# A change to a kernel

A Trainium2 kernel in raw Bass. Each change is traced through the code before it is run; then its result is given, and at the end why.

## The inputs

The reference program's inputs, by name, type and shape:

~~~text
L0_attn_hidden_states: float32 [4, 2048, 256]
L0_attn_in_proj_w: float32 [1024, 256]
L0_attn_conv_w: float32 [512, 4]
L0_attn_conv_b: float32 [512]
L0_attn_x_proj_w: float32 [96, 512]
L0_attn_dt_proj_w: float32 [512, 64]
L0_attn_dt_proj_b: float32 [512]
L0_attn_A_log: float32 [512, 16]
L0_attn_D_param: float32 [512]
L0_attn_out_proj_w: float32 [256, 512]
L0_ffn_wqkv: float32 [2, 256, 1536]
L0_ffn_q_scale: float32 [2, 64]
L0_ffn_k_scale: float32 [2, 64]
L0_ffn_wo: float32 [2, 512, 256]
L0_ffn_ln_g: float32 [2, 256]
L0_ffn_ln_b: float32 [2, 256]
L0_ffn_w1: float32 [2, 256, 1364]
L0_ffn_b1: float32 [2, 1364]
L0_ffn_w2: float32 [2, 682, 256]
L0_ffn_b2: float32 [2, 256]
L1_attn_Wq: float32 [256, 256]
L1_attn_bq: float32 [256]
L1_attn_Wk: float32 [256, 256]
L1_attn_bk: float32 [256]
L1_attn_Wv: float32 [256, 256]
L1_attn_bv: float32 [256]
L1_attn_gamma: float32 [256]
L1_attn_beta: float32 [256]
L1_ffn_gate_w: float32 [64, 256]
L1_ffn_gate_b: float32 [64]
L1_ffn_w1: float32 [64, 176, 256]
L1_ffn_w2: float32 [64, 256, 176]
L1_ffn_w3: float32 [64, 176, 256]
L1_ffn_ws1: float32 [352, 256]
L1_ffn_ws2: float32 [256, 352]
L1_ffn_ws3: float32 [352, 256]
~~~

## The kernel

This version passes the check below. Parts that the changes do not touch are left out, as marked.

~~~python
from contextlib import ExitStack
import numpy as np
import concourse.bass as bass
from concourse import mybir
from concourse.alu_op_type import AluOpType as ALU
F32 = mybir.dt.float32
BF16 = mybir.dt.bfloat16
I32 = mybir.dt.int32
ACT = mybir.ActivationFunctionType
AX = mybir.AxisListType
P = 128
B, L, D = 4, 2048, 256
T = B * L
NT = T // P
WPB = L // P
CH = 512
CT = CH // P
NC = T // CH
# ... lines 19 to 23 left out
HID = int(D * 4 * 2 / 3)
# ... lines 25 to 30 left out
SLOTS = 70
NS = 5
DI, NST, WC, R = 512, 16, 4, 64
Q = DI // P
CPB = L // CH
# ... lines 36 to 46 left out
BJ = -(-HID // NJ)
# ... lines 48 to 54 left out
def program(nc, A, out, book):
# ... lines 56 to 65 left out
    def rows(stage, slot, n, shift=0):
        at = (stage * SLOTS + slot) * P + shift
        return xs[at:at + n, :]
# ... lines 69 to 91 left out
    def sb(name, shape, dt=F32):
        return ctx.enter_context(nc.sbuf_tensor(name + tag, shape, dt))
    def ps(name, cols):
        return ctx.enter_context(nc.psum_tensor(name + tag, [P, cols], F32))
    def sem(name):
        return nc.alloc_semaphore(name + tag)
    return sb, ps, sem
def setup(nc, ctx, A, rows, tabs, ident, identb, mhalf, zrow):
    sb, ps, sem = allocators(nc, ctx)
# ... lines 101 to 104 left out
        sem(n) for n in ("id0", "zrow", "tab_load", "ltab", "zeros", "tabs"))
    s_id1 = sem("id1")
    with nc.Block() as block:
        @block.gpsimd
        def _(pool):
            pool.memset(zrow[:], 0.0).then_inc(s_zrow, 1)
            pool.memset(mhalf[:], -0.5)
            pool.memset(ident[:], 0.0)
            pool.memset(identb[:], 0.0).then_inc(s_id0, 1)
            pool.wait_ge(s_id0, 1)
            for m in (ident, identb):
                pool.affine_select(out=m[:], in_=m[:], compare_op=ALU.not_equal, fill=1.0, base=0,
                                   pattern=[[-1, P]], channel_multiplier=1).then_inc(s_id1, 1)
        @block.vector
        def _(dve):
            dve.wait_ge(s_load, 16 * (1 + 6 * NL))
            for l in range(NL):
                dve.tensor_tensor(out=ltab[:, l], in0=base[:], in1=fac[:, l:l + 1, :].to_broadcast([P, WPB, 4 * DK]),
                                  op=ALU.mult).then_inc(s_ltab, 1)
        @block.sync
        def _(sp):
            sp.dma_start(base[:], A["c_rotary"].rearrange("w p c -> p w c")).then_inc(s_load, 16)
            for l in range(NL):
                for q, nm in enumerate(("L0_ffn_q_scale", "L0_ffn_k_scale")):
                    s = A[nm][l:l + 1, :]
                    o = 2 * q * DK
                    for dst, src in ((o, s), (o + DK, s[:, HK:DK]), (o + DK + HK, s[:, 0:HK])):
                        n = src.shape[1]
                        sp.dma_start(fac[:, l, dst:dst + n], src.to_broadcast([P, n])).then_inc(s_load, 16)
            sp.wait_ge(s_zrow, 1)
            for s in range(NS - 1):
                for b in range(B):
                    sp.dma_start(rows(s, tile_slot(b * WPB), 1, -1), zrow[0:1, :]).then_inc(s_zeros, 16)
            for l in range(NL):
                sp.wait_ge(s_ltab, l + 1)
                sp.dma_start(tabs[l * L:(l + 1) * L, :].rearrange("(w p) c -> p w c", p=P),
                             ltab[:, l]).then_inc(s_tabs, 16)
            sp.wait_ge(s_zeros, 16 * (NS - 1) * B)
            sp.wait_ge(s_tabs, 16 * NL)
def mamba(nc, ctx, A, rows, x_in, ssm_out, ident, mhalf):
    sb, ps, sem = allocators(nc, ctx)
    NG, BANKS, STEPS = 4, 4, Q * 4
    TILES = STEPS * 4
    dl_d = nc.dram_tensor("delta_rows", [2, DI, CH], F32).ap()
    du_d = nc.dram_tensor("drive_rows", [2, DI, CH], F32).ap()
    bc_d = nc.dram_tensor("bc_rows", [2, 2 * NST, CH], F32).ap()
    w_in = sb("w_in", [P, DH, 2 * DI])
    w_xp = sb("w_xp", [P, Q, R + 2 * NST])
    w_dt = sb("w_dt", [R, DI])
    w_out = sb("w_out", [P, Q, D])
    cw = sb("cw", [P, Q, WC])
    cb, dtb, dpar = (sb(n, [P, Q]) for n in ("cb", "dtb", "dpar"))
    am = sb("am", [P, Q, 4, NG])
    skipw = sb("skipw", [P, Q, P])
    taps = sb("taps", [P, Q, WC, P])
    fold = sb("fold", [P, 32])
    one = sb("one", [P, 1])
    xin = sb("xin", [P, CT, D])
    nst, nmv, nrs, nnb = sb("nst", [P, CT, 6]), sb("nmv", [P, CT, 2]), sb("nrs", [P, CT]), sb("nnb", [P, CT])
    xT = sb("mxT", [P, DH, CH])
# ... lines 165 to 174 stand in the diff
    p_acc = ps("p_acc", CH)
    p_f = [ps(f"p_f{k}", CH) for k in range(3)]
    s_win, s_w, s_x, s_sxn, s_st, s_bw = (sem("m_" + n) for n in ("win", "weights", "x", "sxn", "st", "bw"))
    s_rep, s_bcr = ([sem(f"m_{n}{k}") for k in range(2)] for n in ("rep", "bcr"))
    s_dw = [sem(f"m_dw{q}") for q in range(Q)]
    s_one, s_aexp, s_aneg, s_skipw, s_fold, s_taps = (
        sem("m_" + n) for n in ("one", "aexp", "aneg", "skipw", "fold", "taps"))
    s_nst, s_nmv, s_nva, s_nrs, s_nnb, s_nrm = (sem("m_" + n) for n in ("nst", "nmv", "nva", "nrs", "nnb", "nrm"))
    s_tr, s_inx, s_inz, s_xp, s_dt, s_ac, s_op = (sem("m_" + n) for n in ("tr", "inx", "inz", "xp", "dt", "ac", "op"))
# ... lines 184 to 193 stand in the diff
            def turn(f):
                pe.wait_ge(s_nrm, f + 1)
                for h, k in ((0, 2), (1, 0)):
                    if f > 0:
                        pe.wait_ge(s_zr, 4 * (f - 1) + 2 + h)
                    for j in range(CT):
                        ins = pe.transpose(p_f[k][:, j * P:(j + 1) * P], xin[:, j, h * P:(h + 1) * P], ident[:])
                ins.then_inc(s_tr, 1)
            def project(k, o, done):
                for h in range(DH):
                    ins = pe.matmul(p_f[k][:], w_in[:, h, o:o + P], xT[:, h], start=(h == 0), stop=(h == DH - 1))
                ins.then_inc(done, 1)
            def in_x(f, q):
                if q == 0:
                    pe.wait_ge(s_xT, f + 1)
                    if f > 0:
                        pe.wait_ge(s_zr, 4 * f)
                elif q == 3:
                    pe.wait_ge(s_xr, 4 * f + 1)
                project((q + 1) % 3, q * P, s_inx)
            def convolve(f, q):
                if q < 3:
                    pe.wait_ge(s_xr, 4 * f + q + 2)
                else:
                    pe.wait_ge(s_u, 4 * f + 1)
                for i in range(WC):
                    ins = pe.matmul(p_f[(q + 2) % 3][:], taps[:, q, i], xr[:, q, i:i + CH], start=(i == 0),
                                    stop=(i == WC - 1))
                ins.then_inc(s_cv, 1)
# ... lines 223 to 229 stand in the diff
                    pe.wait_ge(s_xd, f + 1)
                elif q == 3:
                    pe.wait_ge(s_rl, 4 * f + 1)
                pe.matmul(p_f[(q + 1) % 3][:], w_dt[:, q * P:(q + 1) * P], xd[0:R, :], start=True,
                          stop=True).then_inc(s_dt, 1)
            def out_proj(e, j):
                half = j // 2
                if j == 0:
                    pe.wait_ge(s_yz, 4 * e + 4)
                if j % 2 == 0:
                    if e + 2 < NC:
                        pe.wait_ge(s_rl, 4 * (e + 2) + 2 + half)
                    elif e + 2 == NC:
                        pe.wait_ge(s_zr, 4 * (NC - 1) + 2 + half)
                    else:
                        pe.wait_ge(s_so, 2 * e)
                for q in range(Q):
                    ins = pe.matmul(p_f[2 - 2 * half][:, (j % 2) * D:(j % 2 + 1) * D],
                                    sz[e % 2][:, q, j * P:(j + 1) * P], w_out[:, q, :], start=(q == 0), stop=(q == Q - 1))
                ins.then_inc(s_op, 1)
            def in_z(f, q):
                if q == 0:
                    pe.wait_ge(s_rl, 4 * f + 4)
                elif q == 3:
                    pe.wait_ge(s_zr, 4 * f + 1)
                elif f > 1:
                    pe.wait_ge(s_so, 2 * (f - 2) + q)
                else:
                    pe.wait_ge(s_rl, 4 * f + 1 + q)
                project((q + 1) % 3, DI + q * P, s_inz)
            def front(c, n):
                if n in (8, 9, 10, 11) and c > 0:
                    out_proj(c - 1, n - 8)
                f = c + 2 if n > 13 else c + 1
                if f < 0 or f >= NC:
                    return
                if n == 0:
                    in_x(f, 2)
                    in_x(f, 3)
                elif n in (1, 2, 3, 4):
                    convolve(f, n - 1)
                elif n == 5:
                    x_proj(f)
                elif n in (6, 7):
                    dt_proj(f, 2 * n - 12)
                    dt_proj(f, 2 * n - 11)
                elif n in (11, 12):
                    in_z(f, n - 11)
                elif n == 13:
                    in_z(f, 2)
                    in_z(f, 3)
                elif n == 14:
                    turn(f)
                elif n == 15:
                    in_x(f, 0)
                    in_x(f, 1)
            def add_states(c, q, g):
                s = (c * Q + q) * NG + g
# ... lines 288 to 295 stand in the diff
                ins.then_inc(s_ac, 1)
            pe.wait_ge(s_win, 16)
            for c in (-2, -1):
                if c == -1:
                    pe.wait_ge(s_w, 16 * WLOADS)
                    pe.wait_ge(s_taps, 1)
                for n in range(STEPS):
                    front(c, n)
            pe.wait_ge(s_skipw, 1)
            pe.wait_ge(s_fold, 1)
            for c in range(NC):
                for n in range(STEPS):
                    front(c, n)
                    add_states(c, n // NG, n % NG)
            for j in range(4):
                out_proj(NC - 1, j)
        @block.scalar
        def _(act):
            def norm(f):
                act.wait_ge(s_nnb, f + 1)
                for j in range(CT):
                    ins = act.activation(xin[:, j], xin[:, j], ACT.Identity, bias=nnb[:, j:j + 1],
                                         scale=nrs[:, j:j + 1])
                ins.then_inc(s_nrm, 1)
            def turn(f):
                if f > 0:
                    act.wait_ge(s_inz, 4 * f)
                act.wait_ge(s_tr, f + 1)
                act.activation(xT[:, 0], p_f[2][:], ACT.Copy)
                act.activation(xT[:, 1], p_f[0][:], ACT.Copy).then_inc(s_xT, 1)
            def in_x(f, q):
                if q == 0:
                    act.wait_ge(s_carry, f + 1)
                act.wait_ge(s_inx, 4 * f + q + 1)
                act.activation(xr[:, q, WC - 1:], p_f[(q + 1) % 3][:], ACT.Copy).then_inc(s_xr, 1)
            def in_z(f, q):
                if q == 0 and f > 1:
                    act.wait_ge(s_op, 4 * (f - 1))
# ... lines 334 to 345 stand in the diff
                act.activation(sz[c % 2][:], sz[c % 2][:], ACT.Silu).then_inc(s_sz, 1)
                act.preload_act_table_set("natural_log_exp_and_others")
            def x_proj(f):
                if f > 0:
                    act.wait_ge(s_dt, 4 * f)
                    act.wait_ge(s_bw, 16 * f)
                act.wait_ge(s_xp, f + 1)
                act.activation(xd[:], p_f[0][0:96, :], ACT.Copy).then_inc(s_xd, 1)
            def dt_proj(f, q):
                if f > 0:
                    act.wait_ge(s_dw[q], 32 * f)
                act.wait_ge(s_dt, 4 * f + q + 1)
                act.activation(ee[:, q], p_f[(q + 1) % 3][:], ACT.Abs, bias=dtb[:, q:q + 1])
                act.activation(dl[:, q], p_f[(q + 1) % 3][:], ACT.Relu, bias=dtb[:, q:q + 1]).then_inc(s_rl, 1)
            def softplus(f, half):
                m, e = 2 * f + half + 1, ee[:, 2 * half:2 * half + 2]
                act.wait_ge(s_rl, 4 * f + 2 * half + 2)
                act.activation(e, e, ACT.Exp, scale=-1.0).then_inc(s_ea, 1)
                act.wait_ge(s_ea, m)
                act.activation(e, e, ACT.Ln, bias=one[:]).then_inc(s_ln, 1)
            def out_proj(e, half):
                if half == 0 and e > 0:
                    act.wait_ge(s_st, 16 * e)
                act.wait_ge(s_op, 4 * e + 2 * half + 2)
                act.activation(so[:, 2 * half:2 * half + 2].rearrange("p j d -> p (j d)"), p_f[2 - 2 * half][:],
                               ACT.Copy).then_inc(s_so, 1)
            def front(c, n):
                if n == 2 and c >= 0:
                    silu_z(c)
                if n in (10, 12) and c > 0:
                    out_proj(c - 1, (n - 10) // 2)
                if n == 13 and c + 2 < NC:
                    norm(c + 2)
                f = c + 2 if n > 14 else c + 1
                if f < 0 or f >= NC:
                    return
                if n in (0, 1):
                    in_x(f, 2 * n)
                    in_x(f, 2 * n + 1)
                elif n in (3, 5):
                    silu_u(f, (n - 3) // 2)
                elif n == 6:
                    x_proj(f)
                elif n == 7:
                    dt_proj(f, 0)
                    dt_proj(f, 1)
                elif n == 8:
                    softplus(f, 0)
                    dt_proj(f, 2)
                elif n == 9:
                    dt_proj(f, 3)
                elif n == 10:
                    softplus(f, 1)
                elif n in (12, 13):
                    in_z(f, n - 12)
                elif n == 14:
                    in_z(f, 2)
                    in_z(f, 3)
# ... lines 404 to 413 stand in the diff
                if g == 0:
                    act.wait_ge(s_rep[use % 2], 128 * (use // 2 + 1))
                for j in range(4):
                    i = (use * NG + g) * 4 + j
                    if i >= BANKS:
                        save_last(i - BANKS)
                    act.activation(p_h[:, (i % BANKS) * CH:(i % BANKS + 1) * CH], dlrep[use % 2][:, j], ACT.Exp,
                                   scale=am[:, q, j, g:g + 1]).then_inc(s_ex, 1)
            for n in range(STEPS):
                front(-2, n)
            act.wait_ge(s_w, 16 * WLOADS)
            act.wait_ge(s_one, 1)
            for n in range(STEPS):
                front(-1, n)
                if n == 6:
                    act.activation(am[:], am[:], ACT.Exp).then_inc(s_aexp, 1)
            act.wait_ge(s_aneg, 1)
            for c in range(NC):
                for n in range(STEPS):
                    decay(c, n // NG, n % NG)
                    front(c, n)
            out_proj(NC - 1, 0)
            out_proj(NC - 1, 1)
        @block.vector
        def _(dve):
            def stats(c):
                dve.wait_ge(s_x, 16 * (c + 1))
                for j in range(CT):
                    ins = dve.bn_stats(nst[:, j], xin[:, j])
                ins.then_inc(s_nst, 1)
                dve.wait_ge(s_nst, c + 1)
                for j in range(CT):
                    ins = dve.bn_aggr(nmv[:, j], nst[:, j])
                ins.then_inc(s_nmv, 1)
                dve.wait_ge(s_nmv, c + 1)
                dve.tensor_scalar(nnb[:], nmv[:, :, 0], -1.0, None, ALU.mult)
                dve.tensor_scalar(nrs[:], nmv[:, :, 1], 1e-5, None, ALU.add).then_inc(s_nva, 1)
            def scan(i):
# ... lines 452 to 470 stand in the diff
                                  in1=crep[c % 2][:, s % NG], op=ALU.mult).then_inc(s_hc, 1)
            def gate(c, q):
                dve.wait_ge(s_sz, c + 1)
                dve.wait_ge(s_ac, (c * Q + q + 1) * NG)
                dve.tensor_tensor(out=sz[c % 2][:, q], in0=p_acc[:], in1=sz[c % 2][:, q], op=ALU.mult).then_inc(s_yz, 1)
            dve.memset(one[:], 1.0).then_inc(s_one, 1)
            stats(0)
            dve.wait_ge(s_w, 16 * WLOADS)
            for q in range(Q):
                for i in range(WC):
                    ins = dve.tensor_scalar(taps[:, q, i], ident[:], cw[:, q, i:i + 1], None, ALU.mult)
            ins.then_inc(s_taps, 1)
            stats(1)
            dve.tensor_reduce(fold[:], ident[:].rearrange("p (a m) -> p m a", a=4), AX.X, ALU.add).then_inc(s_fold, 1)
            for q in range(Q):
                ins = dve.tensor_scalar(skipw[:, q], ident[:], dpar[:, q:q + 1], None, ALU.mult)
            ins.then_inc(s_skipw, 1)
            dve.wait_ge(s_aexp, 1)
            dve.tensor_scalar(am[:], am[:], -1.0, None, ALU.mult).then_inc(s_aneg, 1)
            scan(0)
            for c in range(NC):
                for n in range(STEPS):
                    for j in range(4):
# ... lines 494 to 500 stand in the diff
                    if n == 5 and c + 2 < NC:
                        stats(c + 2)
            gate(NC - 1, Q - 1)
        @block.gpsimd
        def _(pool):
            def rstd(c):
                pool.wait_ge(s_nva, c + 1)
                pool.tensor_tensor(out=nrs[:], in0=nrs[:], in1=mhalf[:, 0:CT], op=ALU.pow).then_inc(s_nrs, 1)
                pool.wait_ge(s_nrs, c + 1)
                pool.tensor_tensor(out=nnb[:], in0=nnb[:], in1=nrs[:], op=ALU.mult).then_inc(s_nnb, 1)
            def carry(f):
                if f > 0:
                    pool.wait_ge(s_cv, 4 * f)
                if f % CPB == 0:
                    pool.memset(xr[:, :, 0:WC - 1], 0.0).then_inc(s_carry, 1)
# ... lines 516 to 526 stand in the diff
                if g == 0:
                    pool.wait_ge(s_rep[use % 2], 128 * (use // 2 + 1))
                if g == 0 and q == 0:
                    pool.wait_ge(s_bcr[c % 2], 128 * (c // 2 + 1))
                if s > 1:
                    pool.wait_ge(s_sc, 4 * (s - 1))
                pool.tensor_tensor(out=db[s % 2][:], in0=durep[use % 2][:],
                                   in1=brep[c % 2][:, g:g + 1, :].to_broadcast([P, 4, CH]),
                                   op=ALU.mult).then_inc(s_db, 1)
            carry(0)
            rstd(0)
            rstd(1)
# ... lines 539 to 552 stand in the diff
                if c > 0:
                    sp.wait_ge(s_tr, c)
                    sp.wait_ge(s_sxn, 16 * c)
                sp.dma_start(xin[:], tiles(x_in[c * CH:(c + 1) * CH, :])).then_inc(s_x, 16)
            def store_xn(c):
                sp.wait_ge(s_nrm, c + 1)
                sp.dma_start(tiles(rows(0, chunk_slot(c), CH)), xin[:]).then_inc(s_sxn, 16)
            def store_out(e):
                sp.wait_ge(s_so, 2 * e + 2)
                sp.dma_start(tiles(ssm_out[(e + 1) * CH:(e + 2) * CH, :]), so[:]).then_inc(s_st, 16)
            def spread_bc(f):
                k = f % 2
                sp.wait_ge(s_xd, f + 1)
# ... lines 566 to 572 stand in the diff
                        sp.dma_start(dst[32 * a:32 * a + 32].rearrange("p g t -> p (g t)"),
                                     bc_d[k, o + 4 * a:o + 4 * a + 4, :].rearrange("g t -> (g t)").unsqueeze(0)
                                     .to_broadcast([32, NG * CH])).then_inc(s_bcr[k], 16)
            def store_delta(f, q):
                sp.wait_ge(s_sp, 4 * f + q + 1)
                sp.dma_start(dl_d[f % 2, q * P:(q + 1) * P, :], dl[:, q]).then_inc(s_dw[q], 16)
                sp.wait_ge(s_du, 4 * f + q + 1)
                sp.dma_start(du_d[f % 2, q * P:(q + 1) * P, :], du[:, q]).then_inc(s_dw[q], 16)
            def spread_delta(c, q):
                use = c * Q + q
                if use > 1:
                    sp.wait_ge(s_ex, 16 * (use - 1))
                    sp.wait_ge(s_db, NG * (use - 1))
                sp.wait_ge(s_dw[q], 32 * (c + 1))
                for dst, src in ((dlrep, dl_d), (durep, du_d)):
                    for a in range(4):
                        sp.dma_start(dst[use % 2][32 * a:32 * a + 32], src[c % 2, q * P:(q + 1) * P, :].rearrange(
                            "(j p) t -> p j t", p=32)).then_inc(s_rep[use % 2], 16)
            load_x(0)
            sp.dma_start(w_in[:], A["L0_attn_in_proj_w"].rearrange("(c p) n -> p c n", p=P)).then_inc(s_win, 16)
            sp.dma_start(cw[:], A["L0_attn_conv_w"].rearrange("(q p) n -> p q n", p=P)).then_inc(s_w, 16)
            for dst, nm in ((cb, "L0_attn_conv_b"), (dtb, "L0_attn_dt_proj_b"), (dpar, "L0_attn_D_param")):
                for q in range(Q):
                    sp.dma_start(dst[:, q:q + 1], A[nm].unsqueeze(1)[q * P:(q + 1) * P, :]).then_inc(s_w, 16)
            sp.dma_start(w_xp[:], A["L0_attn_x_proj_w"].rearrange("(q p) n -> p q n", p=P)).then_inc(s_w, 16)
            sp.dma_start(w_dt[:], A["L0_attn_dt_proj_w"]).then_inc(s_w, 16)
            for a in range(4):
                sp.dma_start(am[32 * a:32 * a + 32].rearrange("p q j g -> p (q j) g"),
                             A["L0_attn_A_log"][:, 4 * a:4 * a + 4].rearrange("(r p) g -> p r g", p=32)).then_inc(s_w, 16)
            sp.dma_start(w_out[:], A["L0_attn_out_proj_w"].rearrange("(q p) n -> p q n", p=P)).then_inc(s_w, 16)
            store_xn(0)
            load_x(1)
            spread_bc(0)
            store_xn(1)
            store_delta(0, 0)
            spread_delta(0, 0)
            for q in (1, 2, 3):
                store_delta(0, q)
            for c in range(NC):
                spread_delta(c, 1)
                if c + 2 < NC:
                    load_x(c + 2)
                spread_delta(c, 2)
                if c + 1 < NC:
# ... lines 617 to 623 stand in the diff
                if c + 1 < NC:
# ... lines 625 to 630 stand in the diff
WLOADS = 20
def attention(nc, ctx, A, rows, tabs, l, ident, identb, mhalf, xb_d):
    sb, ps, sem = allocators(nc, ctx, f"_{l}")
    wqkv = sb("wqkv", [P, DH, 3 * INNER])
    wo = sb("wo", [P, INNER // P, D])
    hx = [sb(f"hx{k}", [P, D]) for k in range(2)]
    tab = [sb(f"tab{k}", [P, 4, DK]) for k in range(2)]
    mskb, msk = sb("mskb", [P, 2, 2 * P], BF16), sb("msk", [P, 2, 2 * P])
    res = [sb(f"res{k}", [P, D]) for k in range(2)]
    xo = [sb(f"xo{k}", [P, D]) for k in range(2)]
    hT = sb("hT", [P, DH, P])
    sq = sb("sq", [P, 2 * INNER])
    n2 = [sb(f"n2{k}", [P, 2 * H]) for k in range(2)]
    rn = [sb(f"rn{k}", [P, 2 * H]) for k in range(2)]
    qsc = [sb(f"qsc{u}", [P, H]) for u in range(RING)]
    rc, rsn = sb("rot_cos", [P, 2 * INNER]), sb("rot_sin", [P, 2 * INNER])
    qkT = [sb(f"qkT{u}", [P, 2 * INNER]) for u in range(RING)]
    vv = [sb(f"v{u}", [P, INNER]) for u in range(RING)]
    prob, probT = [sb(f"prob{h}", [P, H // 2, 2 * P]) for h in "AB"], sb("probT", [P, H // 2, 2, P])
    nb = sb("nb", [P, H])
    den = [sb(f"den{k}", [P, H]) for k in range(2)]
    rden = sb("rden", [P, H])
    o_sb, oT = sb("o_sb", [P, INNER]), sb("oT", [P, INNER])
    p_qk, p_v, p_s, p_t, p_o = (ps(n, w) for n, w in (
        ("p_qk", 2 * INNER), ("p_v", INNER), ("p_s", 2 * INNER), ("p_t", 2 * INNER), ("p_o", INNER)))
    ZR = 4
    NZ = NE * CAP // (ZR * P)
    slot_zeros = sb("slot_zeros", [P, ZR * EXT]) if l == 0 else None
    s_w, s_none, s_zeros, s_zeroed = (sem(n) for n in ("a_weights", "a_none", "a_zeros", "a_zeroed"))
    s_hx, s_tab, s_res, s_out = ([sem(f"a_{n}{k}") for k in range(2)] for n in ("hx", "tab", "res", "out"))
    s_hT, s_qk, s_v, s_qkT, s_oT, s_wo = (sem("a_" + n) for n in ("hT", "qk", "v", "qkT", "oT", "wo"))
    s_s, s_nb, s_exp, s_pt, s_pe, s_pa, s_pv = (
        [sem(f"a_{n}{h}") for h in "AB"] for n in ("s", "nb", "exp", "pt", "pe", "pa", "pv"))
    s_mskb, s_msk = sem("a_mskb"), sem("a_msk")
    s_hTe, s_sq, s_ve, s_qkTe, s_oTe = (sem("a_" + n) for n in ("hT_ev", "sq", "v_ev", "qkT_ev", "oT_ev"))
    s_rs, s_n2, s_n2c, s_rden, s_o, s_xo = (sem("a_" + n) for n in ("rs", "n2", "n2c", "rden", "o", "xo"))
    s_rn, s_rot, s_qsc, s_kn = (sem("a_" + n) for n in ("rn", "rot", "qsc", "kn"))
    qk4 = p_qk[:].rearrange("p (a h c) -> p a h c", a=2, h=H)
    rc4 = rc[:].rearrange("p (a h c) -> p a h c", a=2, h=H)
    rs4 = rsn[:].rearrange("p (a h c) -> p a h c", a=2, h=H)
    pf = [x[:].rearrange("p j c -> p (j c)") for x in prob]
    tf = probT[:].rearrange("p j w c -> p (j w c)")
    def head_at(half, j):
        return 4 * half + 2 * (j % 2) + j // 2
    with nc.Block() as block:
        @block.tensor
        def _(pe):
            def turn_in(f):
                pe.wait_ge(s_hx[f % 2], 32 * (f // 2 + 1))
                if f > 0:
                    pe.wait_ge(s_ve, f)
                for c in range(DH):
                    ins = pe.transpose(p_v[:, c * P:(c + 1) * P], hx[f % 2][:, c * P:(c + 1) * P], ident[:])
                ins.then_inc(s_hT, 1)
            def queries_keys(f):
                if f > 0:
# ... lines 687 to 706 left out
            def scores(t, half):
# ... lines 708 to 716 left out
                for a in range(2):
                    for w, there in enumerate((qkT[(t - 1) % RING], here)):
                        for g in range(2):
                            c = (2 * half + a) * P
                            at = ((2 * g + a) * 2 + w) * P
                            ins = pe.matmul(p_s[:, at:at + P], here[g * DK:(g + 1) * DK, c:c + P],
                                            there[g * DK:(g + 1) * DK, INNER + c:INNER + c + P],
                                            start=True, stop=True, skip_group_check=True)
# ... lines 725 to 737 left out
            def weighted_values(t, half):
# ... lines 739 to 744 left out
                for j in range(4):
                    h = head_at(half, j)
                    for w, u in enumerate(((t - 1) % RING, t % RING)):
                        ins = pe.matmul(p_o[:, h * DK:(h + 1) * DK], probT[:, j, w, :], vv[u][:, h * DK:(h + 1) * DK],
                                        start=(w == 0), stop=(w == 1), skip_group_check=True)
# ... lines 750 to 788 left out
        def _(act):
            def turn_out(t):
# ... lines 791 to 793 left out
                act.activation(oT[:], p_o[:], ACT.Copy).then_inc(s_oTe, 1)
            def turn_in(f):
# ... lines 796 to 798 left out
                act.activation(hT[:].rearrange("p c t -> p (c t)"), p_v[:, 0:D], ACT.Copy).then_inc(s_hTe, 1)
            def exps(t, half):
# ... lines 801 to 803 left out
                for j in range(4):
                    h = head_at(half, j)
                    ins = act.activation(prob[half][:, j], prob[half][:, j], ACT.Exp, bias=nb[:, h:h + 1], scale=-1.0,
                                         accum_out=den[t % 2][:, h:h + 1])
                ins.then_inc(s_exp[half], 1)
            def turn_prob(t, half):
# ... lines 810 to 814 left out
                act.activation(tf[:, 0:INNER], p_t[:, 0:INNER], ACT.Copy).then_inc(s_pa[half], 1)
            def turn_qk(f):
# ... lines 817 to 819 left out
                act.activation(qkT[f % RING][:], p_qk[:], ACT.Copy).then_inc(s_qkTe, 1)
# ... lines 821 to 825 left out
            def values(f):
# ... lines 827 to 829 left out
                act.activation(vv[f % RING][:], p_v[:], ACT.Copy).then_inc(s_ve, 1)
# ... lines 831 to 953 left out
        def _(sp):
            def load_tile(f):
# ... lines 956 to 962 left out
                at = (l * WPB + f % WPB) * P
                sp.dma_start(tab[k][:].rearrange("p a c -> p (a c)"), tabs[at:at + P, :]).then_inc(s_tab[k], 16)
# ... lines 965 to 986 left out
def gated(nc, ctx, A, rows, l, ident, mhalf):
    sb, ps, sem = allocators(nc, ctx, f"_{l}")
# ... lines 989 to 1007 left out
    with nc.Block() as block:
        @block.sync
        def _(sp):
            def load_h(c):
                if c > 1:
                    sp.wait_ge(s_norm, c - 1)
                for src, cols in ((0, slice(0, P)), (-1, slice(P, D))):
                    sp.dma_start(h[c % 2][:, :, cols],
                                 tiles(rows(2 * l + 1, chunk_slot(c), CH, src)[:, cols])).then_inc(s_h[c % 2], 16)
            sp.dma_start(w1[:], A["L0_ffn_w1"][l].rearrange("(c p) n -> p c n", p=P)).then_inc(s_w, 16)
            b1f = A["L0_ffn_b1"][l].unsqueeze(1)
            for j in range(NJ):
                n = BLK[j]
                sp.dma_start(w2[0:n, j, :], A["L0_ffn_w2"][l, j * BJ:j * BJ + n, :]).then_inc(s_w, 16)
                for q in range(2):
                    at = q * HID + j * BJ
                    sp.dma_start(b1[0:n, q, j:j + 1], b1f[at:at + n, :]).then_inc(s_w, 16)
# ... lines 1025 to 1083 left out
        def _(act):
            act.wait_ge(s_w, 16 * GLOADS)
            for c in range(NC):
                for j in range(NJ):
# ... lines 1088 to 1091 left out
                    act.activation(gg[k][0:n, :], p_g[k][0:n, :], ACT.Gelu, bias=b1[0:n, 1, j:j + 1]).then_inc(s_gelu, 1)
# ... lines 1093 to 1162 left out
def route(nc, ctx, A, rows, x_in, ssm_out, xb_d, x1_d, xn1_d, y_d, kv_d, ident, mhalf, zrow):
    sb, ps, sem = allocators(nc, ctx)
# ... lines 1165 to 1200 left out
    p_h = [ps(f"rp_h{k}", CH) for k in range(2)]
    lg = p_l[:, 0:CT * NE].rearrange("p (j e) -> p j e", j=CT)
    s_w, s_x, s_cs, s_sx1, s_sz, s_kvo, s_y0 = (
        sem("r_" + n) for n in ("weights", "x", "cs", "sx1", "sz", "kvo", "y0"))
    s_sxn, s_disp = ([sem(f"r_{n}{k}") for k in range(2)] for n in ("sxn", "disp"))
    s_tr, s_kp, s_ksum, s_kvsum, s_lg, s_pos, s_sp, s_z = (
# ... lines 1207 to 1210 left out
    s_lsum, s_lrec, s_sc, s_sb, s_m8, s_m6, s_mr, s_mkf, s_mb, s_ms, s_ma = (
# ... lines 1212 to 1217 left out
    with nc.Block() as block:
        @block.sync
        def _(sp):
# ... lines 1221 to 1246 left out
            for c in range(NC):
                u = c % CPB
# ... lines 1249 to 1258 left out
                if u == CPB - 1:
                    b = c // CPB
# ... lines 1261 to 1269 left out
        def _(pe):
# ... lines 1271 to 1296 left out
            def shared(c, j):
# ... lines 1298 to 1300 left out
                for q in range(2):
                    for f in range(DH):
                        ins = pe.matmul(p_h[q][0:n, :], ws13[:, f, q, o:o + n], xT[:, f, :], start=(f == 0),
                                        stop=(f == DH - 1))
                ins.then_inc(s_sp, 1)
# ... lines 1306 to 1314 left out
            def key_sums(c):
                u = c % CPB
                if u == 0 and c > 0:
                    pe.wait_ge(s_kvst, c // CPB)
                pe.wait_ge(s_ka, c + 1)
                for j in range(CT):
                    ins = pe.matmul(p_ks, ones[:], kg[:, j], start=(u == 0 and j == 0), stop=False, skip_group_check=True)
# ... lines 1322 to 1324 left out
                for j in range(CT):
                    for f in range(DH):
                        fs = slice(f * P, (f + 1) * P)
                        ins = pe.matmul(p_kv[:, fs], kr[:, j, fs], vg[:, j, fs], start=False,
                                        stop=(u == CPB - 1 and j == CT - 1 and f == DH - 1), skip_group_check=True)
# ... lines 1330 to 1354 left out
        def _(act):
            def front(f):
                act.wait_ge(s_x, 48 * (f + 1))
                act.activation(f0[:], f0[:], ACT.Silu).then_inc(s_sf, 1)
            def turn(f):
                if f > 0:
                    act.wait_ge(s_lg, f)
                    act.wait_ge(s_kp, 4 * f)
                    act.wait_ge(s_sp, NJS * f)
                act.wait_ge(s_tr, f + 1)
                act.activation(xT[:].rearrange("p f t -> p (f t)"), p_tr[:], ACT.Copy).then_inc(s_xT, 1)
            def keys(c):
# ... lines 1367 to 1369 left out
                for j in range(CT):
                    act.wait_ge(s_kp, 4 * c + j + 1)
                    act.activation(kg[:, j], p_k[j % 2][:, 0:D], ACT.Gelu).then_inc(s_kg, 1)
                    act.activation(vg[:, j], p_k[j % 2][:, D:2 * D], ACT.Copy).then_inc(s_vg, 1)
            def gate_scores(c):
                if c > 0:
                    act.wait_ge(s_sc, c)
                act.wait_ge(s_lsub, c + 1)
                act.activation(lex[:], lsub[:], ACT.Exp).then_inc(s_lex, 1)
            def shared(c, j):
# ... lines 1380 to 1382 left out
                act.wait_ge(s_sp, NJS * c + j + 1)
                act.activation(sg[0:n, :], p_h[0][0:n, :], ACT.Silu).then_inc(s_sg, 1)
            def shared_out(c):
# ... lines 1386 to 1388 left out
                act.activation(zs[:].rearrange("p j d -> p (j d)"), p_tr[:], ACT.Copy).then_inc(s_zs, 1)
# ... lines 1390 to 1402 left out
        def _(dve):
# ... lines 1404 to 1441 left out
            def key_sums(c):
                b = c // CPB
# ... lines 1444 to 1455 left out
            def choose(c):
# ... lines 1457 to 1462 left out
                dve.tensor_tensor(out=xe[k][:, :, D:D + NE], in0=lex[:], in1=each(lrec), op=ALU.mult).then_inc(s_sc, 1)
                dve.wait_ge(s_sc, c + 1)
# ... lines 1465 to 1509 left out
            def shared(c, j):
# ... lines 1511 to 1514 left out
                dve.tensor_tensor(out=sh[0:n, j], in0=p_h[1][0:n, :], in1=sg[0:n, :], op=ALU.mult).then_inc(s_sh, 1)
# ... lines 1516 to 1523 left out
            for c in range(NC):
# ... lines 1525 to 1532 left out
                if c % CPB == CPB - 1:
# ... lines 1534 to 1572 left out
def experts(nc, ctx, A, xb_d, y_d, ident):
    sb, ps, sem = allocators(nc, ctx)
# ... lines 1575 to 1587 left out
    with nc.Block() as block:
# ... lines 1589 to 1632 left out
        def _(act):
            for m in range(0, NE, 2):
                for e in (m, m + 1):
# ... lines 1636 to 1638 left out
                    act.activation(xT[e % 2][:].rearrange("p f t -> p (f t)"), p_t[e % 2][:, 0:D],
                                   ACT.Copy).then_inc(s_xT, 1)
                for e in (m, m + 1):
# ... lines 1642 to 1644 left out
                    act.activation(sg[e % 2][:].rearrange("p b t -> p (b t)"), p_g[e % 2][0:EB, 0:2 * P],
                                   ACT.Silu).then_inc(s_sg, 1)
# ... lines 1647 to 1683 left out
def final(nc, ctx, A, x1_d, xn1_d, y_d, kv_d, out_rows, ident, mhalf):
    sb, ps, sem = allocators(nc, ctx)
    xn, x1, ym = ([sb(f"{n}{k}", [P, CT, D]) for k in range(CPB)] for n in ("fxn", "fx1", "fym"))
# ... lines 1687 to 1702 left out
    s_xn, s_x1, s_ym = ([sem(f"f_{n}{k}") for k in range(CPB)] for n in ("xn", "x1", "ym"))
# ... lines 1704 to 1709 left out
    with nc.Block() as block:
        @block.sync
        def _(sp):
            def loads(f):
                k, rowsf = f % CPB, slice(f * CH, (f + 1) * CH)
                if f >= CPB:
                    sp.wait_ge(s_fin, f - CPB + 1)
# ... lines 1717 to 1729 left out
            for c in range(NC):
                if c % CPB == 0:
                    b = c // CPB
# ... lines 1733 to 1743 left out
        def _(pe):
            def queries(f):
                if f > 0:
                    pe.wait_ge(s_xT, f)
                pe.wait_ge(s_xn[f % CPB], 16 * (f // CPB + 1))
                for h in range(DH):
                    for j in range(CT):
                        ins = pe.transpose(p_tr[:, h * CH + j * P:h * CH + (j + 1) * P],
                                           xn[f % CPB][:, j, h * P:(h + 1) * P], ident[:])
# ... lines 1753 to 1762 left out
            def attend(c):
# ... lines 1764 to 1771 left out
                if c % CPB == 0:
                    pe.wait_ge(s_kv, 16 * (c // CPB + 1))
# ... lines 1774 to 1776 left out
                for j in range(CT):
                    for f in range(DH):
                        at = j * D + f * P
                        ins = pe.matmul(p_o[:, at:at + P], qrT[:, f, j * P:(j + 1) * P], kv[:, f * P:(f + 1) * P],
# ... lines 1781 to 1790 left out
        def _(act):
            def queries(f):
# ... lines 1793 to 1795 left out
                act.activation(xT[:].rearrange("p f t -> p (f t)"), p_tr[:], ACT.Copy).then_inc(s_xT, 1)
# ... lines 1797 to 1800 left out
            def attend(c):
# ... lines 1802 to 1804 left out
                act.activation(qrT[:].rearrange("p f t -> p (f t)"), p_t2[:], ACT.Copy).then_inc(s_qrT, 1)
                act.wait_ge(s_ym[c % CPB], 16 * (c // CPB + 1))
                act.activation(ym[c % CPB][:], ym[c % CPB][:], ACT.Silu).then_inc(s_sy, 1)
# ... lines 1808 to 1813 left out
        def _(dve):
# ... lines 1815 to 1829 left out
            def attend(c):
                s1, u = s1_[c % 2], c % CPB
# ... lines 1832 to 1842 left out
                dve.wait_ge(s_xn[u], 16 * (c // CPB + 1))
# ... lines 1844 to 1878 left out
        def _(pool):
# ... lines 1880 to 1882 left out
            def attend(c):
                s1, u = s1_[c % 2], c % CPB
                if c % CPB == 0:
                    pool.wait_ge(s_kv, 16 * (c // CPB + 1))
# ... lines 1887 to 1893 left out
                pool.wait_ge(s_x1[u], 16 * (c // CPB + 1))
# ... lines 1895 to 1902 left out
    half = np.arange(0, DK, 2, dtype=np.float32)
# ... lines 1904 to 1943 left out
~~~

## The check

Each version is built for the chip and then run in the instruction-level simulator with its race detector on. The run must end, and the outputs must be finite and agree with the reference within bounds. A version can fail by a data race, a semaphore race, a deadlock, NaN or inf, wrong values, a read of memory that it has not written, or a refusal by the build. The simulator fills memory that was never written with NaN and refuses most reads of bytes that still belong to an earlier tile.

## Change 1, to the kernel above

~~~diff
--- before.py
+++ after.py
@@ -165,10 +165,12 @@
     xr = sb("xr", [P, Q, WC - 1 + CH])
     xd = sb("xd", [R + 2 * NST, CH])
     ee, dl, du = (sb(n, [P, Q, CH]) for n in ("ee", "dl", "du"))
-    uu, sz = ([sb(f"{n}{k}", [P, Q, CH]) for k in range(2)] for n in ("uu", "sz"))
+    uu = [sb(f"uu{k}", [P, CH]) for k in range(6)]
+    sz = [sb(f"sz{k}", [P, Q, CH]) for k in range(2)]
     brep, crep = ([sb(f"{n}{k}", [P, NG, CH]) for k in range(2)] for n in ("brep", "crep"))
     dlrep, durep = ([sb(f"{n}{k}", [P, 4, CH]) for k in range(2)] for n in ("dlrep", "durep"))
     db, hh = ([sb(f"{n}{k}", [P, 4, CH]) for k in range(m)] for n, m in (("db", 2), ("hh", 2)))
+    hs = [sb(f"hs{k}", [P, CH]) for k in range(2)]
     hlast = sb("hlast", [P, TILES])
     so = sb("so", [P, CT, D])
     p_h = ps("p_h", BANKS * CH)
@@ -184,10 +186,14 @@
     s_xT, s_xr, s_zr, s_u, s_sz, s_xd, s_rl, s_ea, s_ln, s_hl, s_ex, s_so = (
         sem("m_" + n) for n in ("xT", "xr", "zr", "u", "sz", "xd", "rl", "ea", "ln", "hl", "ex", "so"))
     s_carry, s_cv, s_sc, s_hc, s_yz = (sem("m_" + n) for n in ("carry", "cv", "sc", "hc", "yz"))
-    s_sp, s_du, s_db = (sem("m_" + n) for n in ("sp", "du", "db"))
+    s_sp, s_du, s_db, s_hp = (sem("m_" + n) for n in ("sp", "du", "db", "hp"))
     def kept(i):
         b, at = i // (CPB * TILES), i % (CPB * TILES)
         return b * (CPB - 1) * TILES + at + 1
+    def u_at(c, q):
+        return uu[(c * Q + q) % 6]
+    def weighed(i):
+        return 3 * (i // 4) + i % 4
     with nc.Block() as block:
         @block.tensor
         def _(pe):
@@ -223,7 +229,7 @@
             def x_proj(f):
                 pe.wait_ge(s_u, 4 * f + 4)
                 for q in range(Q):
-                    ins = pe.matmul(p_f[0][0:96, :], w_xp[:, q, :], uu[f % 2][:, q], start=(q == 0), stop=(q == Q - 1))
+                    ins = pe.matmul(p_f[0][0:96, :], w_xp[:, q, :], u_at(f, q)[:], start=(q == 0), stop=(q == Q - 1))
                 ins.then_inc(s_xp, 1)
             def dt_proj(f, q):
                 if q == 0:
@@ -288,8 +294,9 @@
                 if g == 0:
                     if s > 0:
                         pe.wait_ge(s_yz, c * Q + q)
-                    pe.matmul(p_acc[:], skipw[:, q], uu[c % 2][:, q], start=True, stop=False, skip_group_check=True)
-                pe.wait_ge(s_hc, 4 * s + 4)
+                    pe.matmul(p_acc[:], skipw[:, q], u_at(c, q)[:], start=True, stop=False, skip_group_check=True)
+                pe.wait_ge(s_hc, 3 * s + 3)
+                pe.wait_ge(s_hp, s + 1)
                 for j in range(4):
                     ins = pe.matmul(p_acc[32 * j:32 * j + 32, :], fold[:], hh[s % 2][:, j], start=False,
                                     stop=(g == NG - 1), skip_group_check=True)
@@ -334,12 +341,13 @@
                 act.wait_ge(s_inz, 4 * f + q + 1)
                 act.activation(sz[f % 2][:, q], p_f[(q + 1) % 3][:], ACT.Copy).then_inc(s_zr, 1)
             def silu_u(f, half):
-                if half == 0 and f > 1:
-                    act.wait_ge(s_ac, ((f - 2) * Q + 3) * NG + 1)
-                    act.wait_ge(s_du, 4 * (f - 1))
                 for q in (2 * half, 2 * half + 1):
+                    old = f * Q + q - 6
+                    if old >= 0:
+                        act.wait_ge(s_ac, old * NG + 1)
+                        act.wait_ge(s_du, old + 1)
                     act.wait_ge(s_cv, 4 * f + q + 1)
-                    act.activation(uu[f % 2][:, q], p_f[(q + 2) % 3][:], ACT.Silu, bias=cb[:, q:q + 1]).then_inc(s_u, 1)
+                    act.activation(u_at(f, q)[:], p_f[(q + 2) % 3][:], ACT.Silu, bias=cb[:, q:q + 1]).then_inc(s_u, 1)
                 act.preload_act_table_set("natural_log_exp_and_others")
             def silu_z(c):
                 act.wait_ge(s_zr, 4 * c + 4)
@@ -404,10 +412,14 @@
                 elif n == 15:
                     turn(f)
             def save_last(i):
-                act.wait_ge(s_hc, i + 1)
+                if i % 4 == 0:
+                    act.wait_ge(s_sc, i + 1)
+                    src = hs[i // 4 % 2][:, CH - 1:CH]
+                else:
+                    act.wait_ge(s_hc, weighed(i))
+                    src = p_h[:, (i % BANKS + 1) * CH - 1:(i % BANKS + 1) * CH]
                 if i // TILES % CPB != CPB - 1:
-                    at = (i % BANKS + 1) * CH - 1
-                    act.activation(hlast[:, i % TILES:i % TILES + 1], p_h[:, at:at + 1], ACT.Copy).then_inc(s_hl, 1)
+                    act.activation(hlast[:, i % TILES:i % TILES + 1], src, ACT.Copy).then_inc(s_hl, 1)
                     act.wait_ge(s_hl, kept(i))
             def decay(c, q, g):
                 use = c * Q + q
@@ -452,19 +464,24 @@
                 c, s, j = i // TILES, i // 4, i % 4
                 first = c % CPB == 0
                 bank = p_h[:, (i % BANKS) * CH:(i % BANKS + 1) * CH]
+                state = hs[s % 2][:] if j == 0 else bank
                 if j == 0:
                     dve.wait_ge(s_db, s + 1)
+                    if s > 1:
+                        dve.wait_ge(s_hp, s - 1)
+                        if (i - 8) // TILES % CPB != CPB - 1:
+                            dve.wait_ge(s_hl, kept(i - 8))
                 if not first:
                     dve.wait_ge(s_hl, kept(i - TILES))
                 dve.wait_ge(s_ex, i + 1)
-                dve.tensor_tensor_scan(out=bank, data0=bank, data1=db[s % 2][:, j],
+                dve.tensor_tensor_scan(out=state, data0=bank, data1=db[s % 2][:, j],
                                        initial=0.0 if first else hlast[:, i % TILES:i % TILES + 1], op0=ALU.mult,
                                        op1=ALU.add).then_inc(s_sc, 1)
             def weigh(i):
                 c, s, j = i // TILES, i // 4, i % 4
-                if s % STEPS == 0 and j == 0:
+                if s % STEPS == 0 and j == 1:
                     dve.wait_ge(s_bcr[c % 2], 128 * (c // 2 + 1))
-                if j == 0 and s > 1:
+                if j == 1 and s > 1:
                     dve.wait_ge(s_ac, s - 1)
                 dve.wait_ge(s_sc, i + 1)
                 dve.tensor_tensor(out=hh[s % 2][:, j], in0=p_h[:, (i % BANKS) * CH:(i % BANKS + 1) * CH],
@@ -494,7 +511,8 @@
                         i = (c * STEPS + n) * 4 + j
                         if i + 1 < NC * TILES:
                             scan(i + 1)
-                        weigh(i)
+                        if j > 0:
+                            weigh(i)
                         use = c * Q + n // NG
                         if n % NG == 0 and j == 1 and use > 0:
                             gate((use - 1) // Q, (use - 1) % Q)
@@ -516,11 +534,20 @@
                 else:
                     pool.tensor_copy(xr[:, :, 0:WC - 1], xr[:, :, CH:CH + WC - 1]).then_inc(s_carry, 1)
             def delta(f, q):
-                m = 4 * f + q
                 pool.wait_ge(s_ln, 2 * f + q // 2 + 1)
                 pool.tensor_tensor(out=dl[:, q], in0=dl[:, q], in1=ee[:, q], op=ALU.add).then_inc(s_sp, 1)
-                pool.wait_ge(s_sp, m + 1)
-                pool.tensor_tensor(out=du[:, q], in0=dl[:, q], in1=uu[f % 2][:, q], op=ALU.mult).then_inc(s_du, 1)
+            def weighted(f, q):
+                pool.wait_ge(s_sp, 4 * f + q + 1)
+                pool.tensor_tensor(out=du[:, q], in0=dl[:, q], in1=u_at(f, q)[:], op=ALU.mult).then_inc(s_du, 1)
+            def weigh(s):
+                c = s // STEPS
+                if s % STEPS == 0:
+                    pool.wait_ge(s_bcr[c % 2], 128 * (c // 2 + 1))
+                if s > 1:
+                    pool.wait_ge(s_ac, s - 1)
+                pool.wait_ge(s_sc, 4 * s + 1)
+                pool.tensor_tensor(out=hh[s % 2][:, 0], in0=hs[s % 2][:], in1=crep[c % 2][:, s % NG],
+                                   op=ALU.mult).then_inc(s_hp, 1)
             def drive(c, q, g):
                 use = c * Q + q
                 s = use * NG + g
@@ -539,14 +566,23 @@
             carry(1)
             for q in range(Q):
                 delta(0, q)
+                weighted(0, q)
             for c in range(NC):
                 for n in range(STEPS):
                     drive(c, n // NG, n % NG)
+                    if c + n > 0:
+                        weigh(c * STEPS + n - 1)
+                    if n == 6 and c + 2 < NC:
+                        carry(c + 2)
                     if n == 8 and c + 2 < NC:
                         rstd(c + 2)
-                        carry(c + 2)
-                    if n in (9, 10, 11, 12) and c + 1 < NC:
-                        delta(c + 1, n - 9)
+                    if n in (9, 11, 13, 15) and c + 1 < NC:
+                        delta(c + 1, n // 2 - 4)
+                    if n in (10, 12, 14) and c + 1 < NC:
+                        weighted(c + 1, n // 2 - 5)
+                    if n == 0 and c > 0:
+                        weighted(c, 3)
+            weigh(NC * STEPS - 1)
         @block.sync
         def _(sp):
             def load_x(c):
@@ -566,7 +602,8 @@
                 sp.dma_start(bc_d[k], xd[R:96, :]).then_inc(s_bw, 16)
                 if f > 1:
                     sp.wait_ge(s_db, STEPS * (f - 1))
-                    sp.wait_ge(s_hc, TILES * (f - 1))
+                    sp.wait_ge(s_hc, 3 * STEPS * (f - 1))
+                    sp.wait_ge(s_hp, STEPS * (f - 1))
                 sp.wait_ge(s_bw, 16 * (f + 1))
                 for a in range(4):
                     for o, dst in ((0, brep[k]), (NST, crep[k])):
@@ -617,7 +654,7 @@
                     spread_bc(c + 1)
                 spread_delta(c, 3)
                 if c + 1 < NC:
-                    for q in range(Q):
+                    for q in range(3):
                         store_delta(c + 1, q)
                 if c > 0:
                     store_out(c - 1)
@@ -625,6 +662,8 @@
                     spread_delta(c + 1, 0)
                 if c + 2 < NC:
                     store_xn(c + 2)
+                if c + 1 < NC:
+                    store_delta(c + 1, 3)
             store_out(NC - 1)
             sp.wait_ge(s_sxn, 16 * NC)
             sp.wait_ge(s_st, 16 * NC)
~~~

### Trace

1. The hunks in order.
   - Buffers: `uu` becomes six [P, CH] slots and `sz` keeps its shape. `hs` is two new [P, CH] buffers.
   - Names: semaphore `s_hp`, and helpers `u_at` and `weighed`.
   - PE: `x_proj` and the `skipw` matmul read `u_at`. `add_states` waits on `s_hc` 3s+3 and `s_hp` s+1.
   - ACT: `silu_u` waits per slot on `s_ac` and `s_du`. `save_last` takes j=0 from `hs`.
   - DVE: the j=0 scan writes `hs`, and `weigh` runs only for j=1..3.
   - Pool: `delta` is split into `delta` and `weighted`; `weigh(s)` is new; `carry` moves to n=6.
   - SP: `spread_bc` has new counts, and `store_delta(c+1, 3)` moves after `store_xn(c+2)`.

2. Space and operands. Old `uu` took 2·4·512·4 = 16384 bytes per partition. New `uu` takes 12288 and `hs` 4096, so the sum is unchanged. The j=0 scan reads PSUM `bank` and SBUF `db` and writes SBUF. That gives one PSUM tensor input, within the Trainium skill's PSUM limit for VectorE. Pool's `weigh` touches only `hs`, `crep` and `hh`, all SBUF, so GpSimd's bar from PSUM is respected. Every [P, CH] shape matches.

3. Counts of `s_hc`. DVE increments three times per step, so after (s, j) the value is 3s+j, which is `weighed(i)`. For i=5 this gives 3+1=4: three from s=0, then j=1 of s=1. PE's 3s+3 covers j=3. Pool gives one `s_hp` per s in order, from `weigh(c * STEPS + n - 1)` through the final `weigh(NC * STEPS - 1)`, so s+1 is exact for s=0, 16 and 255.

4. Can ACT overwrite bank 0 too early? Since `BANKS` is 4, tile i uses bank j. Before the exp of tile i+4 into bank 0, `save_last(i)` waits `s_sc` i+1, the scan being the only reader of that bank. For j>0 the wait on `weighed(i)` covers DVE's `weigh`, the last reader on another engine, and where ACT saves the last column from the bank, its own wait on `kept(i)` covers that read. The overwrite of `hlast[i]` also follows scan i, its reader. Both reuses are ordered.

5. Can `hs[s % 2]` be overwritten while still read? Pool reads it in `weigh(s-2)`, and the scan waits `s_hp` s-1, which includes it. ACT reads column 511 in `save_last(i-8)`, and the scan waits `kept(i - 8)`. At s=2 this is `kept(0)`=1, the first save. If i-8 lies in a batch's last chunk, ACT does not read at all, matching the skipped wait. Reads of fresh data wait `s_sc` 4s+1 on both engines.

6. `hh[s % 2]` now has two writers in disjoint columns. Pool waits `s_ac` s-1 for column 0, and DVE waits the same at j=1, its first write of the step. PE needs both sets. `crep` reuse by `spread_bc(f)` waits 48(f-1) and 16(f-1), which covers all weighing of chunk f-2. Pool also has its own `s_bcr` wait, while DVE's moved with its first use to j=1.

7. Ring of six. Slot (4f+q)%6 was last used by old=4f+q-6. Its readers are `x_proj`, the `skipw` matmul and Pool's product. `s_ac` old·4+1 is the first `add_states` of that use, after the `skipw` matmul and the earlier `x_proj` on PE. `s_du` old+1 is valid because products issue in order: 0, 1, 2 at n=10, 12, 14, and 3 at the next n=0. No reader is missed.

8. Can `silu_u` hang? For f=c+1, q=3, old is 4c+1, so ACT at n=5 needs `add_states` of step 4.
   - That needs DVE's weighing of (4, 3), which stands behind scan (5, 0).
   - The scan needs exp (5, 0), which `decay` issues before `front` on ACT.
   - It also needs `drive` 5 and `weigh(3)`. Pool issues `weigh(3)` at n=4 and `drive` 5 first at n=5; `weigh(4)` follows at once.
   - PE at n=4 runs `convolve(f, 3)`, needing `s_u` 4f+1 from ACT n=3, then `add_states`. `x_proj`, which needs the q=3 result, comes at n=5.
   The chain is open. For q=2, old=4c needs step 0; q=0 and q=1 need steps 8 and 12 of the previous chunk.

9. Steady Pool/DVE ordering. Scan (s, 0) is issued in DVE step s-1 and needs `weigh(s-2)`, which Pool runs in step s-1 after `drive(s-1)`. That drive waits `s_sc` 4(s-2), already behind. `weigh(s-2)` waits `s_ac` s-3, also behind. Does the gate at n=4, j=1 close a loop? It needs step 3 on PE, hence `weigh(3)`, which follows only `drive(4)`. `drive(4)` waits the scans through step 2 and the spread, neither behind the gate.

10. Moved `carry(c+2)` at n=6 waits `s_cv` 4(c+2), reached by `convolve(c+1, 3)` on PE n=4. That guards both the tail read and the head write of `xr`; ACT's next `in_x` waits `s_carry`. PE n=4 needs nothing from Pool past n=4, apart from products already made, so the earlier place closes.

11. Split delta. `delta(c+1, q)` at n=9, 11, 13, 15 needs `s_ln` from ACT n=8 or n=10. ACT at n=10 first runs `out_proj(c-1, 0)`, whose PE work at n=8 and 9 needs `s_rl` from n=7. Neither depends on Pool past n=9. `weighted` waits the matching `s_sp`. The next write of `dl`, `ee` or `du` for q is held by `s_dw[q]` 32f, reached only after both stores, which wait `s_sp` and `s_du`.

12. SP order. `store_delta(c+1, 3)` needs Pool's product at (c+1, 0), after `drive(c+1,0,0)`. That drive needs `spread_delta(c+1, 0)`, issued earlier on SP, with `s_dw[0]` from an earlier store. `store_xn(c+2)` waits ACT's norm at n=13 of chunk c, needing Pool's `rstd` at n=8. Then `spread_delta(c+1, 1)` follows in time for `drive` at n=4. `spread_bc(c+1)` waits `s_hp` 16c, the weighing at Pool (c, 0), while SP stands past `spread_delta(c, 2)`: reachable. At c=15 the stores for c+1 are skipped, and product (15, 3) was already stored from trip 14.

13. DRAM rows `dl_d` and `du_d`: store (f, q) follows Pool work of f, which comes after drives that waited `s_rep` for chunk f-2. `s_dw[q]` never carries two chunks at once, because `spread_delta` waits its full 32 first. No ambiguous wait arises.

14. No fault stands. The riskiest new access is the rewrite of `hs[s % 2]`, closed by `dve.wait_ge(s_hp, s - 1)` with the `kept(i - 8)` wait. The tightest dependency is the ring wait at n=5, which step 8 finds open. The arithmetic is the same product on another engine. The forecast is a pass.

Verdict before the run: it passes the check (chance of passing: 90 in 100).

### Result

The version passed the check. It also gave the right result on a Trainium2 chip.

## Why change 1 passed

A near version deadlocked:

~~~text
DeadlockException: Deadlock detected!
simulate(): machine quiescent with 14 timeline(s) still parked — deadlock:
  Core 0: DVE waits for ACT, ACT waits for DVE.
  Core 0: DVE is stuck at I-9233 (EventSemaphore, just before kernel.py:476): m_hl (Sem142) is 192 and must be >= 193. ACT I-4453 (Activation, kernel.py:422) would add 1, but comes 112 instructions after I-4258, where ACT is stuck; 575 more instructions would add to it.
  Core 0: ACT is stuck at I-4258 (Activation, kernel.py:432): m_hc (Sem148) is 149 and must be >= 150.
~~~

From that version to this one:

~~~diff
--- before.py
+++ after.py
@@ -470,5 +470,6 @@
                     if s > 1:
                         dve.wait_ge(s_hp, s - 1)
-                        dve.wait_ge(s_hl, kept(i - 8))
+                        if (i - 8) // TILES % CPB != CPB - 1:
+                            dve.wait_ge(s_hl, kept(i - 8))
                 if not first:
                     dve.wait_ge(s_hl, kept(i - TILES))
~~~

The easiest place to break is reuse of `hs[s % 2]`. The scan of tile i overwrites a state that Pool's `weigh(s-2)` and ACT's `save_last(i - 8)` may still read. `dve.wait_ge(s_hp, s - 1)` covers Pool, and `dve.wait_ge(s_hl, kept(i - 8))` covers ACT, but only where ACT really saves. ACT increments `s_hl` only if `i // TILES % CPB != CPB - 1`, so one batch gives 192 increments, from three chunks of 64 tiles. In the fourth chunk nothing reads `hs` for a save, and the new `if` skips the wait there.

The near version waited always. At tile 200, i-8 is 192, the first tile of chunk 3, and `kept(192)` is 193. Only the save of tile 256 could add that count. The message shows `m_hl` 192 against 193. The loop runs `scan(i + 1)` before `weigh(i)`, so `weigh(199)` stood behind the stuck scan. ACT's `save_last(199)` waits `weighed(199)` = 3·49 + 3 = 150, and the message shows `m_hc` 149. ACT could not get past that wait to tile 256.

The deciding rule comes from the code: a count may be awaited only if its increment can occur without anything that the waiter issues after that wait. The message confirms it.

The trace in hindsight. The forecast was right. Step 5 decided it: it set the skipped wait beside ACT's skipped read in a batch's last chunk, though it did not work out that an unconditional wait would ask for 193 when only 192 can come before the save of tile 256.

Step 10 is false in "PE n=4 needs nothing from Pool past n=4". PE's `add_states` at n=4 waits `s_hp` for 5, which `weigh(4)` gives at Pool n=5, as step 8 itself says. The carry still closes, because `convolve(f, 3)` comes before `add_states` on PE and Pool reaches `weigh(4)` before the carry at n=6.

Step 11 goes wrong in the same way with "Neither depends on Pool past n=9". ACT runs `decay` before `front`, and at n=10 its `save_last` of tile (9, 3) needs DVE's `weigh`, which stands behind scan (10, 0) and so behind Pool's `drive` at n=10. It still closes, because that drive comes before `delta(c+1, 2)` at n=13, the first to need `s_ln` from ACT n=10.

The passing run settles the doubts about hangs in steps 8, 9 and 12 for this program.

To carry over. When a new wait guards reuse of a buffer whose reader increments only under a condition, check that the wait carries the same condition for the earlier tile, and work the count by hand at the first tile where the reader skips.
